# Macaron transformer block (MoE FFN, causal attention, MoE FFN) as one hand-synchronised five-engine kernel

A Trainium2 kernel in raw Bass, reviewed for correctness before it was run.

## The reference

~~~python
import numpy as np
import jax
import jax.numpy as jnp
def _softmax(x, axis=-1):
    return jax.nn.softmax(x, axis=axis)
def _gelu(x):
    return jax.nn.gelu(x, approximate=True)
def _silu(x):
    return jax.nn.silu(x)
def _sigmoid(x):
    return jax.nn.sigmoid(x)
def _layernorm(x, axis=-1, eps=1e-05):
    m = jnp.mean(x, axis=axis, keepdims=True)
    v = jnp.var(x, axis=axis, keepdims=True)
    return (x - m) / jnp.sqrt(v + eps)
def _scatter_add(tgt, idx, src, axis=0):
    return tgt.at[idx].add(src)
def _segment_sum(src, seg, n):
    return jax.ops.segment_sum(src, seg, n)
kernel_name = 'mk_macaron_d1_jaxref_r8_359144'
def setup_inputs(seed: int=0):
    np.random.seed(seed)
    _w = jnp.asarray
    def _L0_attn_setup():
        import jax, jax.numpy as jnp
        import numpy as np
        N_EMBD = 128
        N_HEAD = 16
        HEAD_SIZE = 64
        LN_EPS = 0.001
        key = jax.random.key(seed)
        ks = jax.random.split(key, 7)
        B, S, D, H, E = (4, 256, N_EMBD, N_HEAD, HEAD_SIZE)
        x = jax.random.normal(ks[0], (B, S, D), dtype=jnp.float32)
        scale = 1.0 / np.sqrt(D)
        Wq = jax.random.normal(ks[1], (H, D, E), dtype=jnp.float32) * scale
        Wk = jax.random.normal(ks[2], (H, D, E), dtype=jnp.float32) * scale
        Wv = jax.random.normal(ks[3], (H, D, E), dtype=jnp.float32) * scale
        Wo = jax.random.normal(ks[4], (H * E, D), dtype=jnp.float32) * scale
        gamma = jnp.ones((D,), dtype=jnp.float32)
        beta = jnp.zeros((D,), dtype=jnp.float32)
        return {'x': x, 'Wq': Wq, 'Wk': Wk, 'Wv': Wv, 'Wo': Wo, 'gamma': gamma, 'beta': beta}
    _L0_attn_in = _L0_attn_setup()
    def _L0_ffn_setup():
        import jax, jax.numpy as jnp
        import numpy as np
        D_MODEL = 128
        D_FF = 512
        N_EXPERTS = 8
        TOP_K = 2
        def _ffn(x, w1, b1, w2, b2):
            h = jax.nn.gelu(x @ w1.T + b1)
            return h @ w2.T + b2
        key = jax.random.key(seed)
        ks = jax.random.split(key, 12)
        s = 0.02
        x = jax.random.normal(ks[0], (4, 256, D_MODEL), dtype=jnp.float32)
        shared_w1 = jax.random.normal(ks[1], (D_FF, D_MODEL), dtype=jnp.float32) * s
        shared_b1 = jnp.zeros((D_FF,), dtype=jnp.float32)
        shared_w2 = jax.random.normal(ks[2], (D_MODEL, D_FF), dtype=jnp.float32) * s
        shared_b2 = jnp.zeros((D_MODEL,), dtype=jnp.float32)
        router_w = jax.random.normal(ks[3], (N_EXPERTS, D_MODEL), dtype=jnp.float32) * s
        router_b = jnp.zeros((N_EXPERTS,), dtype=jnp.float32)
        spec_w1 = jax.random.normal(ks[4], (N_EXPERTS, D_FF, D_MODEL), dtype=jnp.float32) * s
        spec_b1 = jnp.zeros((N_EXPERTS, D_FF), dtype=jnp.float32)
        spec_w2 = jax.random.normal(ks[5], (N_EXPERTS, D_MODEL, D_FF), dtype=jnp.float32) * s
        spec_b2 = jnp.zeros((N_EXPERTS, D_MODEL), dtype=jnp.float32)
        return dict(x=x, shared_w1=shared_w1, shared_b1=shared_b1, shared_w2=shared_w2, shared_b2=shared_b2, router_w=router_w, router_b=router_b, spec_w1=spec_w1, spec_b1=spec_b1, spec_w2=spec_w2, spec_b2=spec_b2)
    _L0_ffn_in = _L0_ffn_setup()
    _d = {'L0_attn_x': _L0_attn_in['x'], 'L0_attn_Wq': _L0_attn_in['Wq'], 'L0_attn_Wk': _L0_attn_in['Wk'], 'L0_attn_Wv': _L0_attn_in['Wv'], 'L0_attn_Wo': _L0_attn_in['Wo'], 'L0_attn_gamma': _L0_attn_in['gamma'], 'L0_attn_beta': _L0_attn_in['beta'], 'L0_ffn_shared_w1': _L0_ffn_in['shared_w1'], 'L0_ffn_shared_b1': _L0_ffn_in['shared_b1'], 'L0_ffn_shared_w2': _L0_ffn_in['shared_w2'], 'L0_ffn_shared_b2': _L0_ffn_in['shared_b2'], 'L0_ffn_router_w': _L0_ffn_in['router_w'], 'L0_ffn_router_b': _L0_ffn_in['router_b'], 'L0_ffn_spec_w1': _L0_ffn_in['spec_w1'], 'L0_ffn_spec_b1': _L0_ffn_in['spec_b1'], 'L0_ffn_spec_w2': _L0_ffn_in['spec_w2'], 'L0_ffn_spec_b2': _L0_ffn_in['spec_b2']}
    _x0 = _d['L0_attn_x']
    _d['L0_attn_x'] = jax.random.normal(jax.random.fold_in(jax.random.key(seed), 1), (2, 1024, 128), dtype=_x0.dtype)
    del _x0
    return _d
def reference(L0_attn_x, L0_attn_Wq, L0_attn_Wk, L0_attn_Wv, L0_attn_Wo, L0_attn_gamma, L0_attn_beta, L0_ffn_shared_w1, L0_ffn_shared_b1, L0_ffn_shared_w2, L0_ffn_shared_b2, L0_ffn_router_w, L0_ffn_router_b, L0_ffn_spec_w1, L0_ffn_spec_b1, L0_ffn_spec_w2, L0_ffn_spec_b2):
    def _L0_attn_ref(x, Wq, Wk, Wv, Wo, gamma, beta):
        import jax, jax.numpy as jnp
        import numpy as np
        N_EMBD = 128
        N_HEAD = 16
        HEAD_SIZE = 64
        LN_EPS = 0.001
        B, S, D = x.shape
        H, _, E = Wq.shape
        q = jnp.einsum('bsd,hde->bhse', x, Wq)
        k = jnp.einsum('bsd,hde->bhse', x, Wk)
        v = jnp.einsum('bsd,hde->bhse', x, Wv)
        scores = jnp.einsum('bhse,bhte->bhst', q, k)
        causal = jnp.tril(jnp.ones((S, S), dtype=bool))
        scores = jnp.where(causal, scores / jnp.sqrt(jnp.float32(E)), jnp.float32(-jnp.inf))
        attn = jax.nn.softmax(scores, axis=-1)
        out = jnp.einsum('bhst,bhte->bhse', attn, v)
        heads = out.transpose(0, 2, 1, 3).reshape(B, S, H * E)
        y = x + heads @ Wo
        mu = jnp.mean(y, axis=-1, keepdims=True)
        var = jnp.mean(jnp.square(y - mu), axis=-1, keepdims=True)
        y = (y - mu) * jax.lax.rsqrt(var + LN_EPS) * gamma + beta
        return y
    def _L0_ffn_ref(x, shared_w1, shared_b1, shared_w2, shared_b2, router_w, router_b, spec_w1, spec_b1, spec_w2, spec_b2):
        import jax, jax.numpy as jnp
        import numpy as np
        D_MODEL = 128
        D_FF = 512
        N_EXPERTS = 8
        TOP_K = 2
        def _ffn(x, w1, b1, w2, b2):
            h = jax.nn.gelu(x @ w1.T + b1)
            return h @ w2.T + b2
        B, T, D = x.shape
        xf = x.reshape(-1, D)
        U = xf.shape[0]
        logits = xf @ router_w.T + router_b
        routing = jax.nn.softmax(logits, axis=-1)
        sel_w, sel_idx = jax.lax.top_k(routing, TOP_K)
        sel_w = sel_w / sel_w.sum(axis=-1, keepdims=True)
        comb = jnp.zeros_like(routing).at[jnp.arange(U)[:, None], sel_idx].set(sel_w)
        shared_out = _ffn(xf, shared_w1, shared_b1, shared_w2, shared_b2)
        def body(acc, params):
            w1, b1, w2, b2, we = params
            return (acc + we[:, None] * _ffn(xf, w1, b1, w2, b2), None)
        acc0 = jnp.zeros_like(shared_out)
        acc, _ = jax.lax.scan(body, acc0, (spec_w1, spec_b1, spec_w2, spec_b2, comb.T))
        return (shared_out + acc).reshape(B, T, D)
    x = L0_attn_x
    x = x + 0.5 * _L0_ffn_ref(_layernorm(x, axis=-1), L0_ffn_shared_w1, L0_ffn_shared_b1, L0_ffn_shared_w2, L0_ffn_shared_b2, L0_ffn_router_w, L0_ffn_router_b, L0_ffn_spec_w1, L0_ffn_spec_b1, L0_ffn_spec_w2, L0_ffn_spec_b2)
    x = x + _L0_attn_ref(_layernorm(x, axis=-1), L0_attn_Wq, L0_attn_Wk, L0_attn_Wv, L0_attn_Wo, L0_attn_gamma, L0_attn_beta)
    x = x + 0.5 * _L0_ffn_ref(_layernorm(x, axis=-1), L0_ffn_shared_w1, L0_ffn_shared_b1, L0_ffn_shared_w2, L0_ffn_shared_b2, L0_ffn_router_w, L0_ffn_router_b, L0_ffn_spec_w1, L0_ffn_spec_b1, L0_ffn_spec_w2, L0_ffn_spec_b2)
    return x
_drawn_inputs = setup_inputs
def setup_inputs(seed=0):
    import zlib
    import numpy as np
    out = dict(_drawn_inputs(seed))
    spreads = {'L0_attn_gamma': (1.0, 0.2),
     'L0_attn_beta': (0.0, 0.1),
     'L0_ffn_shared_b1': (0.0, 0.334),
     'L0_ffn_shared_b2': (0.0, 0.1),
     'L0_ffn_router_b': (0.0, 0.1),
     'L0_ffn_spec_b1': (0.0, 0.516),
     'L0_ffn_spec_b2': (0.0, 0.1)}
    factors = {}
    for name, (base, spread) in spreads.items():
        noise = np.random.default_rng([zlib.crc32(name.encode()), seed]).standard_normal(out[name].shape)
        drawn = base * np.exp(spread * noise) if base else spread * noise
        out[name] = jnp.asarray(drawn.astype(out[name].dtype))
    for name, factor in factors.items():
        out[name] = (out[name] * factor).astype(out[name].dtype)
    return out
~~~

## The kernel

A first version; none has passed the check yet.

The kernel computes both half-weighted MoE feed-forward layers and the 16-head causal attention between them without leaving the chip, using raw semaphores on five engine streams. Projections and scores use fp16 high/low splits to keep near-fp32 accuracy, while the router, the down projections and PV stay in fp32. Attention is software-pipelined over 32 (head, batch) items: projection runs three periods ahead, the row-max pass two ahead, and PV one behind, with the steady periods in a hardware loop. Large buffers are shared between phases, such as `stage`/`xT` with `probs` and `hid` with `qsks`.

~~~python
import concourse.bass as bass
from concourse import mybir
from contextlib import ExitStack
def macaron_block_kernel(nc, x, w1s, w1e, w2s, w2e, b1s, b1e, b2s, b2e, rw, rb, wq, wk, wv, wo, gamma, beta, out):
    f32, f16, bf16 = mybir.dt.float32, mybir.dt.float16, mybir.dt.bfloat16
    ALU, ACT, AX = mybir.AluOpType, mybir.ActivationFunctionType, mybir.AxisListType
    P = 128
    D = x.shape[2]
    NT = x.shape[1]
    S = 1024
    NB = NT * P // S
    QT = S // P
    E = wq.shape[2]
    NH = wq.shape[1]
    NEX = w1e.shape[1] + 1
    F = w1e.shape[2]
    FC = F // P
    TB = 4
    NBLK = NT // TB
    BLK = TB * P
    EPS, EPS_Y = 1e-5, 1e-3
    W1_UP = 64.0
    WA_UP = 16.0
    M_UP = 64.0
    NEG = -1e30
    SCALE = float(E) ** -0.5
    NHEADS = NB * NH
    VW = E + 1
    PAIRS = NH * E // P
    KCH = [(j, P * j, 512 - P * j) for j in range(4)] + [(j, 512, 512) for j in range(4)] + \
          [(j, P * j, S - P * j) for j in range(4, QT)]
    NCH = len(KCH)
    POFF = [sum(c[2] for c in KCH[:k]) for k in range(NCH)]
    PW = sum(c[2] for c in KCH)
    KIDX = {(j, 0 if q0 < 512 else 1): k for k, (j, q0, n) in enumerate(KCH)}
    DIAG = [k for k, (j, q0, n) in enumerate(KCH) if q0 == P * j]
    QCH = [(i, 0, P * (i + 1)) for i in range(4)] + \
          [c for i in range(4, QT) for c in ((i, 0, 512), (i, 512, P * (i + 1) - 512))]
    assert len(QCH) == NCH
    BLOCKS = [(i, j) for i in range(QT) for j in range(i + 1)]
    BPS = len(BLOCKS) // NCH
    PROJ_SLOTS = {3: 0, 5: 1, 7: 2, 9: 3}
    T_SLOTS = {1: 0, 3: 1}
    WO_SLOTS = {5: 0, 7: 1}
    V_SLOT = 10
    ctx = ExitStack()
    with ctx:
        def sb(name, shape, dt=f32):
            return ctx.enter_context(nc.sbuf_tensor(name, shape, dt))
        def sem(name):
            return ctx.enter_context(nc.semaphore(name))
        bank = [ctx.enter_context(nc.psum_tensor(f"bank{i}", [P, 512], f32)) for i in range(8)]
        res = sb("res", [P, NT, D])
        acc = sb("acc", [P, NT, D])
        xn = sb("xn", [P, NT, D])
        xh = sb("xh", [P, NT * P], f16)
        xl = sb("xl", [P, NT * P], f16)
        stats = sb("stats", [P, NT, 6])
        mv = sb("mv", [P, NT, 2])
        veps = sb("veps", [P, NT])
        sd = sb("sd", [P, NT])
        rstd = sb("rstd", [P, NT])
        w1h = sb("w1h", [P, NEX * F], f16)
        w1l = sb("w1l", [P, NEX * F], f16)
        w2 = sb("w2", [P, NEX, FC, D])
        b1 = sb("b1", [P, NEX * FC])
        b2 = sb("b2", [NEX, D])
        rw_sb = sb("rw_sb", [P, NEX - 1])
        rb_sb = sb("rb_sb", [P, NEX - 1])
        wqk_h = sb("wqk_h", [P, 2 * NH * 2 * E], f16)
        wqk_l = sb("wqk_l", [P, 2 * NH * 2 * E], f16)
        wqk_h5, wqk_l5 = (w[:, :].rearrange("p (i h r e) -> p i h r e", i=2, h=NH, r=2) for w in (wqk_h, wqk_l))
        wv_h = sb("wv_h", [P, NH * E], f16)
        wv_l = sb("wv_l", [P, NH * E], f16)
        wo_sb = sb("wo_sb", [P, PAIRS, D])
        gam = sb("gam", [P, D])
        bet = sb("bet", [P, D])
        identf = sb("identf", [P, P])
        identh = sb("identh", [P, P], f16)
        identb = sb("identb", [P, P], bf16)
        tri = sb("tri", [P, P], bf16)
        rev = sb("rev", [P, NEX - 1])
        lg = sb("lg", [P, NT, NEX - 1])
        lg2 = sb("lg2", [P, NT, NEX - 1])
        pr = sb("pr", [P, NT, NEX - 1])
        rk = sb("rk", [P, NT, NEX - 1])
        sel = [sb(f"sel{i}", [P, NT, NEX - 1]) for i in range(2)]
        top = [sb(f"top{i}", [P, NT]) for i in range(2)]
        first = sb("first", [P, NT])
        comb = sb("comb", [P, NT, NEX])
        probs = [sb(f"probs{i}", [P, PW]) for i in range(2)]
        qsks = sb("qsks", [P, 8 * S], f16)
        qs = [qsks[:, i * S:(i + 1) * S] for i in range(4)]
        ks = [qsks[:, (4 + i) * S:(5 + i) * S] for i in range(4)]
        qms = sb("qms", [E + 2, 4 * S], f16)
        qm = [qms[:, i * S:(i + 1) * S] for i in range(4)]
        km = [sb(f"km{i}", [E + 2, S], f16) for i in range(4)]
        vals = [sb(f"vals{i}", [P, QT, VW]) for i in range(4)]
        hpair = [sb(f"hpair{i}", [P, QT, 2 * E]) for i in range(NB)]
        hpT = [sb(f"hpT{i}", [P, BLK]) for i in range(2)]
        stage = probs[0][:, 0:NEX * F]
        xT = probs[1][:, 0:NT * P]
        hid = [qsks[:, :].bitcast(f32)[:, i * FC * BLK:(i + 1) * FC * BLK].rearrange("p (c n) -> p c n", c=FC)
               for i in range(2)]
        combT = qms[:, :].bitcast(f32)[0:NEX, :]
        mpart = sb("mpart", [P, QT, 2])
        negm = sb("negm", [P, QT])
        mhl = sb("mhl", [P, 2 * QT], f16)
        mrows = sb("mrows", [2 * QT, P], f16)
        rsum = sb("rsum", [P, 2, TB])
        S_BANK, A_BANK, O_BANK, J_BANK, V_BANK = bank[0:2], bank[2:4], bank[4:6], bank[6], bank[7]
        H_BANK, Y_BANK, R_BANK, T_BANK = bank[0:4], bank[4:6], bank[6], bank[6:8]
        x_in, rw_in, w1_in, w2_in, b_in, wa_in, wo_in = (sem(n) for n in
            ("x_in", "rw_in", "w1_in", "w2_in", "b_in", "wa_in", "wo_in"))
        w1s_in, out_done = sem("w1s_in"), sem("out_done")
        const_ready, whi_ready, wlo_ready = sem("const_ready"), sem("whi_ready"), sem("wlo_ready")
        zeroed = sem("zeroed")
        var_ready, sd_ready, xn_ready = sem("var_ready"), sem("sd_ready"), sem("xn_ready")
        xT_psum, xT_ready, xh_ready, xl_ready = sem("xT_psum"), sem("xT_ready"), sem("xh_ready"), sem("xl_ready")
        lg_psum, lgm_ready, pr_ready, comb_ready = sem("lg_psum"), sem("lgm_ready"), sem("pr_ready"), sem("comb_ready")
        h_psum, hid_ready, y_psum, acc_ready = sem("h_psum"), sem("hid_ready"), sem("y_psum"), sem("acc_ready")
        cT_psum, cT_ready, b2_psum, b2_added, res_ready = (sem(n) for n in
            ("cT_psum", "cT_ready", "b2_psum", "b2_added", "res_ready"))
        v_psum, v_ready = sem("v_psum"), sem("v_ready")
        proj_done, hi_ready, lo_ready, qm_ready = sem("proj_done"), sem("hi_ready"), sem("lo_ready"), sem("qm_ready")
        aux_done, max_done, mhl_ready, mT_psum, mrows_ready, mrow_in = (sem(n) for n in
            ("aux_done", "max_done", "mhl_ready", "mT_psum", "mrows_ready", "mrow_in"))
        main_done, exp_done, mask_done, pv_done, norm_done = (sem(n) for n in
            ("main_done", "exp_done", "mask_done", "pv_done", "norm_done"))
        hT_psum, hT_ready, wo_psum, y_ready = sem("hT_psum"), sem("hT_ready"), sem("wo_psum"), sem("y_ready")
        dve_step, pool_step = sem("dve_step"), sem("pool_step")
        def head_of(it, c):
            return it * 2 + c // 2 if it is not None else c // 2
        def cnt(per, it, c, plus=0):
            return per * c + plus if it is None else it * (4 * per) + (per * c + plus)
        def wait_count(eng, s, v):
            if not isinstance(v, int) or v > 0:
                eng.wait_ge(s, v)
        def pair_cnt(per, it, c, plus=0):
            done = 2 * (c // 4) + (c % 2)
            return per * done + plus if it is None else it * (2 * per) + (per * done + plus)
        def ends_pair(n, it, c):
            return live(n, it, c) and n % 4 >= 2
        def live(n, it, c):
            return it is not None or 0 <= n < NHEADS
        FIRST = 2
        LAST = FIRST + (NHEADS - 3 - FIRST) // 4 * 4 - 1
        def run_periods(eng, period):
            for t in range(-3, FIRST):
                period(None, t)
            with eng.Fori(0, (LAST + 1 - FIRST) // 4) as it:
                for c in range(FIRST, FIRST + 4):
                    period(it, c)
            for t in range(LAST + 1, NHEADS + 2):
                period(None, t)
        block = ctx.enter_context(nc.Block())
        @block.sync
        def _(sp):
            sp.dma_start(res[:, :, :], x).then_inc(x_in, 16)
            sp.dma_start(rw_sb[:, :], rw).then_inc(rw_in, 16)
            sp.dma_start(rb_sb[:, :], rb.partition_broadcast(P)).then_inc(rw_in, 16)
            sp.dma_start(stage[:, 0:F], w1s).then_inc(w1s_in, 16)
            sp.dma_start(stage[:, F:], w1e.rearrange("p e f -> p (e f)")).then_inc(w1_in, 16)
            sp.dma_start(b1[:, 0:FC], b1s).then_inc(b_in, 16)
            sp.dma_start(b1[:, FC:], b1e.rearrange("p e f -> p (e f)")).then_inc(b_in, 16)
            sp.dma_start(b2[0:1, :], b2s).then_inc(b_in, 16)
            sp.dma_start(b2[1:NEX, :], b2e).then_inc(b_in, 16)
            sp.dma_start(w2[:, 0], w2s).then_inc(w2_in, 16)
            sp.dma_start(w2[:, 1:], w2e).then_inc(w2_in, 16)
            sp.dma_start(gam[:, :], gamma.partition_broadcast(P)).then_inc(wo_in, 16)
            sp.dma_start(bet[:, :], beta.partition_broadcast(P)).then_inc(wo_in, 16)
            sp.dma_start(wo_sb[:, :, :], wo).then_inc(wo_in, 16)
            sp.wait_ge(whi_ready, NEX)
            sp.wait_ge(wlo_ready, NEX)
            for i, w in enumerate((wq, wk, wv)):
                sp.dma_start(stage[:, i * NH * E:(i + 1) * NH * E], w.rearrange("p h e -> p (h e)")).then_inc(wa_in, 16)
            def period(it, c):
                if live(c + 1, it, c):
                    sp.wait_ge(mrows_ready, cnt(1, it, c, 2))
                    sp.dma_start(qm[(c + 1) % 4][E:E + 2, :].rearrange("r (i q) -> r i q", i=QT),
                                 mrows[:, :]).then_inc(mrow_in, 16)
            run_periods(sp, period)
            for g in range(NBLK):
                sp.wait_ge(res_ready, 2 * NBLK + g + 1)
                sp.dma_start(out[:, TB * g:TB * (g + 1), :], res[:, TB * g:TB * (g + 1), :]).then_inc(out_done, 16)
            sp.wait_ge(out_done, 16 * NBLK)
        @block.gpsimd
        def _(pool):
            steps = [0]
            def link(ins):
                steps[0] += 1
                ins.then_inc(pool_step, 1)
                pool.wait_ge(pool_step, steps[0])
            for t in (identf, identh, identb):
                link(nc.gpsimd.memset(t[:, :], 0.0))
                link(nc.gpsimd.affine_select(out=t[:, :], in_=t[:, :], compare_op=ALU.not_equal, fill=1.0, base=0,
                                             pattern=[[-1, P]], channel_multiplier=1))
            link(nc.gpsimd.memset(tri[:, :], 0.0))
            link(nc.gpsimd.affine_select(out=tri[:, :], in_=tri[:, :], compare_op=ALU.is_ge, fill=NEG, base=0,
                                         pattern=[[-1, P]], channel_multiplier=1))
            for e in range(NEX - 1):
                link(nc.gpsimd.memset(rev[:, e:e + 1], float(NEX - 1 - e)))
            for i in range(4):
                link(nc.gpsimd.memset(km[i][E:E + 2, :], M_UP))
            nc.gpsimd.memset(mpart[:, :, :], -3e38)
            nc.gpsimd.memset(comb[:, :, 0:1], 1.0)
            for i in range(4):
                nc.gpsimd.memset(vals[i][:, :, E:VW], 1.0)
            nc.gpsimd.memset(acc[:, :, :], 0.0).then_inc(const_ready, 1)
            def period(it, c):
                for k in DIAG:
                    if k == 8 and live(c + 3, it, c):
                        pool.wait_ge(hi_ready, cnt(4, it, c, 14))
                        if live(c, it, c):
                            pool.wait_ge(mask_done, cnt(8, it, c, 4))
                        wait_count(pool, main_done, cnt(NCH, it, c, 0))
                        pool.nop(nofuse=True)
                        nc.gpsimd.tensor_copy(qm[(c + 3) % 4][0:E, :], qs[(c + 3) % 4][0:E, :]).then_inc(qm_ready, 1)
                    if live(c, it, c):
                        if k in (0, 8):
                            v = cnt(1, it, c, 3 if k == 0 else 4)
                            pool.wait_ge(qm_ready, min(v, NHEADS) if it is None else v)
                        pool.wait_ge(exp_done, cnt(NCH, it, c, k + 1))
                        pool.nop(nofuse=True)
                        d = probs[c % 2][:, POFF[k]:POFF[k] + P]
                        nc.gpsimd.affine_select(out=d, in_=d, compare_op=ALU.is_ge, fill=0.0, base=0,
                                                pattern=[[1, P]], channel_multiplier=-1).then_inc(mask_done, 1)
            run_periods(pool, period)
            pool.wait_ge(xn_ready, 3 * NT)
            nc.gpsimd.memset(acc[:, :, :], 0.0).then_inc(zeroed, 1)
        @block.scalar
        def _(act):
            def root(u):
                act.wait_ge(var_ready, u + 1)
                nc.scalar.activation(sd[:, :], veps[:, :], ACT.Sqrt).then_inc(sd_ready, 1)
            def evacuate_transposes(v):
                for g in range(NBLK):
                    act.wait_ge(xT_psum, v * NBLK + g + 1)
                    nc.scalar.copy(xT[:, g * BLK:(g + 1) * BLK], T_BANK[g % 2][:, :]).then_inc(xT_ready, 1)
                    nc.scalar.copy(xh[:, g * BLK:(g + 1) * BLK], T_BANK[g % 2][:, :]).then_inc(xh_ready, 1)
            def ffn(f):
                act.wait_ge(lgm_ready, f + 1)
                nc.scalar.activation(pr[:, :, :], pr[:, :, :], ACT.Exp).then_inc(pr_ready, 1)
                def gelu_step(it, c):
                    e = c // NBLK if it is None else it + c // NBLK
                    for j in range(FC):
                        act.wait_ge(h_psum, cnt(FC, it, c, f * NEX * NBLK * FC + j + 1))
                        wait_count(act, y_psum, cnt(TB, it, c, TB * (f * NEX * NBLK - 1)))
                        act.nop(nofuse=True)
                        nc.scalar.activation(hid[c % 2][:, j, :], H_BANK[j][:, :], ACT.Gelu_apprx_tanh,
                                             bias=b1[:, bass.ds(e * FC + j, 1)],
                                             scale=1.0 / W1_UP).then_inc(hid_ready, 1)
                if f == 0:
                    act.wait_ge(b_in, 64)
                for s in range(2):
                    gelu_step(None, s)
                with act.Fori(0, NEX - 1) as it:
                    for c in range(2, 2 + NBLK):
                        gelu_step(it, c)
                for s in range(NBLK * (NEX - 1) + 2, NBLK * NEX):
                    gelu_step(None, s)
                for g in range(NBLK):
                    act.wait_ge(cT_psum, f * NBLK + g + 1)
                    nc.scalar.copy(combT[:, g * BLK:(g + 1) * BLK], T_BANK[g % 2][0:NEX, :]).then_inc(cT_ready, 1)
            for e in range(NEX):
                act.wait_ge(w1s_in if e == 0 else w1_in, 16)
                nc.scalar.mul(w1h[:, e * F:(e + 1) * F], stage[:, e * F:(e + 1) * F], W1_UP).then_inc(whi_ready, 1)
                if e == 0:
                    root(0)
                    evacuate_transposes(0)
            act.wait_ge(wa_in, 48)
            for i in range(2):
                for r in range(2):
                    src = stage[:, i * NH * E:(i + 1) * NH * E].rearrange("p (h e) -> p h e", e=E)
                    nc.scalar.mul(wqk_h5[:, i, :, r, :], src, WA_UP).then_inc(whi_ready, 1)
            nc.scalar.mul(wv_h[:, :], stage[:, 2 * NH * E:3 * NH * E], WA_UP).then_inc(whi_ready, 1)
            ffn(0)
            root(1)
            evacuate_transposes(1)
            def period(it, c):
                for k in range(NCH):
                    if live(c, it, c):
                        j, q0, n = KCH[k]
                        act.wait_ge(main_done, cnt(NCH, it, c, k + 1))
                        if k == 0:
                            wait_count(act, pv_done, cnt(2, it, c, -2))
                            wait_count(act, mask_done, cnt(8, it, c, -8))
                        nc.scalar.activation(probs[c % 2][:, POFF[k]:POFF[k] + n], S_BANK[k % 2][:, 0:n], ACT.Exp,
                                             scale=SCALE).then_inc(exp_done, 1)
                    if k == 2 and live(c + 1, it, c):
                        act.wait_ge(mT_psum, cnt(1, it, c, 2))
                        wait_count(act, mrow_in, cnt(16, it, c, 16))
                        nc.scalar.copy(mrows[:, :], J_BANK[:, :].bitcast(f16)[0:2 * QT, 0:P]).then_inc(mrows_ready, 1)
                    if k - 1 in PROJ_SLOTS and live(c + 3, it, c):
                        g = PROJ_SLOTS[k - 1]
                        act.wait_ge(proj_done, cnt(4, it, c, 12 + g + 1))
                        dst = (qs if g < 2 else ks)[(c + 3) % 4]
                        nc.scalar.mul(dst[:, 512 * (g % 2):512 * (g % 2) + 512], J_BANK[:, :],
                                      1.0 / WA_UP).then_inc(hi_ready, 1)
                    if k in T_SLOTS and ends_pair(c - 2, it, c):
                        q = T_SLOTS[k]
                        act.wait_ge(hT_psum, pair_cnt(2, it, c - 2, q + 1))
                        wait_count(act, wo_psum, pair_cnt(2, it, c - 2, 0))
                        nc.scalar.copy(hpT[q][:, :], V_BANK[:, :]).then_inc(hT_ready, 1)
                    if k == V_SLOT and live(c + 1, it, c):
                        act.wait_ge(v_psum, cnt(1, it, c, 2))
                        nc.scalar.mul(vals[(c + 1) % 4][:, :, 0:E], V_BANK[:, :].rearrange("p (t e) -> p t e", e=E),
                                      1.0 / WA_UP).then_inc(v_ready, 1)
            run_periods(act, period)
            root(2)
            root(3)
            evacuate_transposes(2)
            ffn(1)
        @block.vector
        def _(dve):
            steps = [0]
            def link(ins):
                steps[0] += 1
                ins.then_inc(dve_step, 1)
                dve.wait_ge(dve_step, steps[0])
            def norm(u, src, eps):
                for t in range(NT):
                    last = nc.vector.bn_stats(stats[:, t, :], src[:, t, :])
                link(last)
                for t in range(NT):
                    last = nc.vector.bn_aggr(mv[:, t, :], stats[:, t, :])
                link(last)
                nc.vector.tensor_scalar(veps[:, :], mv[:, :, 1], eps, None, ALU.add).then_inc(var_ready, 1)
                dve.wait_ge(sd_ready, u + 1)
                link(nc.vector.reciprocal(rstd[:, :], sd[:, :]))
                for t in range(NT):
                    nc.vector.tensor_scalar(xn[:, t, :], src[:, t, :], mv[:, t, 0:1], rstd[:, t:t + 1],
                                            ALU.subtract, ALU.mult).then_inc(xn_ready, 1)
            def low_parts(v):
                for g in range(NBLK):
                    dve.wait_ge(xh_ready, v * NBLK + g + 1)
                    cols = slice(g * BLK, (g + 1) * BLK)
                    nc.vector.tensor_tensor(xl[:, cols], xT[:, cols], xh[:, cols], ALU.subtract).then_inc(xl_ready, 1)
            def over(t):
                return t[:, :].unsqueeze(2).to_broadcast([P, NT, NEX - 1])
            def pick(i, src):
                link(nc.vector.tensor_reduce(top[i][:, :], src, AX.X, ALU.max))
                link(nc.vector.tensor_tensor(rk[:, :, :], src, over(top[i]), ALU.is_equal))
                rv = rev[:, :].unsqueeze(1).to_broadcast([P, NT, NEX - 1])
                link(nc.vector.tensor_tensor(rk[:, :, :], rk[:, :, :], rv, ALU.mult))
                link(nc.vector.tensor_reduce(first[:, :], rk[:, :, :], AX.X, ALU.max))
                link(nc.vector.tensor_tensor(sel[i][:, :, :], rk[:, :, :], over(first), ALU.is_equal))
            def router(f):
                dve.wait_ge(lg_psum, f + 1)
                rbv = rb_sb[:, :].unsqueeze(1).to_broadcast([P, NT, NEX - 1])
                link(nc.vector.tensor_tensor(lg[:, :, :], R_BANK[:, 0:NT * (NEX - 1)].rearrange("p (t e) -> p t e", t=NT),
                                             rbv, ALU.add))
                pick(0, lg[:, :, :])
                nc.vector.tensor_tensor(pr[:, :, :], lg[:, :, :], over(top[0]), ALU.subtract).then_inc(lgm_ready, 1)
                link(nc.vector.scalar_tensor_tensor(lg2[:, :, :].rearrange("p t e -> p (t e)"),
                                                    sel[0][:, :, :].rearrange("p t e -> p (t e)"), NEG,
                                                    lg[:, :, :].rearrange("p t e -> p (t e)"), ALU.mult, ALU.add))
                pick(1, lg2[:, :, :])
                link(nc.vector.tensor_tensor(sel[0][:, :, :], sel[0][:, :, :], sel[1][:, :, :], ALU.add))
                dve.wait_ge(pr_ready, f + 1)
                link(nc.vector.tensor_tensor(lg2[:, :, :], pr[:, :, :], sel[0][:, :, :], ALU.mult))
                link(nc.vector.tensor_reduce(first[:, :], lg2[:, :, :], AX.X, ALU.add))
                link(nc.vector.reciprocal(top[1][:, :], first[:, :]))
                nc.vector.tensor_tensor(comb[:, :, 1:NEX], lg2[:, :, :], over(top[1]), ALU.mult).then_inc(comb_ready, 1)
            def ffn(f):
                router(f)
                dve.wait_ge(comb_ready, f + 1)
                base = f * NEX * NBLK
                def combine_step(it, c):
                    e = c // NBLK if it is None else it + c // NBLK
                    for j in range(TB):
                        t = TB * (c % NBLK) + j
                        if j == 0:
                            dve.wait_ge(y_psum, cnt(TB, it, c, TB * (base + 1)))
                        if c >= NBLK:
                            dve.wait_ge(acc_ready, cnt(TB, it, c, TB * base + j + 1 - TB * NBLK))
                        nc.vector.scalar_tensor_tensor(acc[:, t, :], Y_BANK[c % 2][:, j * P:(j + 1) * P],
                                                       comb[:, t, bass.ds(e, 1)], acc[:, t, :],
                                                       ALU.mult, ALU.add).then_inc(acc_ready, 1)
                if f == 1:
                    dve.wait_ge(zeroed, 1)
                for s in range(NBLK):
                    combine_step(None, s)
                with dve.Fori(0, NEX - 1) as it:
                    for c in range(NBLK, 2 * NBLK):
                        combine_step(it, c)
                dve.wait_ge(acc_ready, TB * (base + NEX * NBLK))
                for g in range(NBLK):
                    dve.wait_ge(b2_psum, f * NBLK + g + 1)
                    av = acc[:, TB * g:TB * (g + 1), :].rearrange("p t d -> p (t d)")
                    rv = res[:, TB * g:TB * (g + 1), :].rearrange("p t d -> p (t d)")
                    ins = nc.vector.tensor_tensor(av, H_BANK[g][:, :], av, ALU.add)
                    ins.then_inc(b2_added, 1)
                    dve.wait_ge(b2_added, f * NBLK + g + 1)
                    ins = nc.vector.scalar_tensor_tensor(rv, av, 0.5, rv, ALU.mult, ALU.add)
                    ins.then_inc(res_ready, 1)
                dve.wait_ge(res_ready, (2 * f + 1) * NBLK)
            dve.wait_ge(const_ready, 1)
            dve.wait_ge(x_in, 16)
            norm(0, res, EPS)
            def split_w1(e):
                dve.wait_ge(whi_ready, e + 1)
                cols = slice(e * F, (e + 1) * F)
                nc.vector.scalar_tensor_tensor(w1l[:, cols], stage[:, cols], W1_UP, w1h[:, cols],
                                               ALU.mult, ALU.subtract).then_inc(wlo_ready, 1)
            split_w1(0)
            low_parts(0)
            dve.wait_ge(rw_in, 32)
            for e in range(1, NEX):
                split_w1(e)
            for i in range(2):
                for r in range(2):
                    dve.wait_ge(whi_ready, NEX + 2 * i + r + 1)
                    src = stage[:, i * NH * E:(i + 1) * NH * E].rearrange("p (h e) -> p h e", e=E)
                    nc.vector.scalar_tensor_tensor(wqk_l5[:, i, :, r, :], src, WA_UP, wqk_h5[:, i, :, r, :],
                                                   ALU.mult, ALU.subtract).then_inc(wlo_ready, 1)
            dve.wait_ge(whi_ready, NEX + 5)
            nc.vector.scalar_tensor_tensor(wv_l[:, :], stage[:, 2 * NH * E:3 * NH * E], WA_UP, wv_h[:, :],
                                           ALU.mult, ALU.subtract).then_inc(wlo_ready, 1)
            ffn(0)
            norm(1, res, EPS)
            low_parts(1)
            dve.wait_ge(xn_ready, 2 * NT)
            link(nc.vector.tensor_copy(acc[:, :, :], xn[:, :, :]))
            def period(it, c):
                for k in range(NCH):
                    if live(c + 2, it, c):
                        i, k0, n = QCH[k]
                        dve.wait_ge(aux_done, cnt(NCH, it, c, 2 * NCH + k + 1))
                        if k == 0:
                            wait_count(dve, mhl_ready, cnt(3, it, c, 4))
                        nc.vector.tensor_reduce(mpart[:, i, k0 // 512:k0 // 512 + 1], A_BANK[k % 2][:, 0:n], AX.X,
                                                ALU.max).then_inc(max_done, 1)
                    if k - 1 in PROJ_SLOTS and live(c + 3, it, c):
                        g = PROJ_SLOTS[k - 1]
                        b = (c + 3) % 4
                        cols = slice(512 * (g % 2), 512 * (g % 2) + 512)
                        dve.wait_ge(hi_ready, cnt(4, it, c, 12 + g + 1))
                        if g < 2:
                            nc.vector.scalar_tensor_tensor(qs[b][E:P, cols], J_BANK[E:P, :], 1.0 / WA_UP, qs[b][E:P, cols],
                                                           ALU.mult, ALU.subtract).then_inc(lo_ready, 1)
                        else:
                            nc.vector.scalar_tensor_tensor(km[b][0:E, cols], J_BANK[0:E, :], 1.0 / WA_UP, ks[b][0:E, cols],
                                                           ALU.mult, ALU.subtract).then_inc(lo_ready, 1)
                    if k in (4, 11) and live(c - 1, it, c):
                        q = k // 11
                        dve.wait_ge(pv_done, cnt(2, it, c, -2 + q + 1))
                        o = O_BANK[q][:, 0:TB * VW].rearrange("p (i e) -> p i e", e=VW)
                        nc.vector.reciprocal(rsum[:, q, :], o[:, :, E]).then_inc(norm_done, 1)
                        dve.wait_ge(norm_done, cnt(4, it, c, -4 + 2 * q + 1))
                        half = slice(E * ((c - 1) // 2 % 2), E * ((c - 1) // 2 % 2) + E)
                        nc.vector.tensor_tensor(hpair[(c - 1) % 2][:, TB * q:TB * (q + 1), half], o[:, :, 0:E],
                                                rsum[:, q, :].unsqueeze(2).to_broadcast([P, TB, E]),
                                                ALU.mult).then_inc(norm_done, 1)
                    if k in WO_SLOTS and ends_pair(c - 2, it, c):
                        q = WO_SLOTS[k]
                        dve.wait_ge(wo_psum, pair_cnt(2, it, c - 2, q + 1))
                        wait_count(dve, y_ready, pair_cnt(2, it, c - 2, q))
                        t0 = QT * (c % 2) + TB * q
                        yv = acc[:, t0:t0 + TB, :].rearrange("p t d -> p (t d)")
                        nc.vector.tensor_tensor(yv, V_BANK[:, :], yv, ALU.add).then_inc(y_ready, 1)
                if live(c + 2, it, c):
                    dve.wait_ge(max_done, cnt(NCH, it, c, 3 * NCH))
                    wait_count(dve, mT_psum, cnt(1, it, c, 2))
                    nc.vector.tensor_reduce(negm[:, :], mpart[:, :, :], AX.X, ALU.max, negate=True).then_inc(mhl_ready, 1)
                    dve.wait_ge(mhl_ready, cnt(3, it, c, 7))
                    nc.vector.tensor_scalar(mhl[:, 0:QT], negm[:, :], 1.0 / M_UP, None, ALU.mult).then_inc(mhl_ready, 1)
                    dve.wait_ge(mhl_ready, cnt(3, it, c, 8))
                    nc.vector.scalar_tensor_tensor(mhl[:, QT:2 * QT], negm[:, :], 1.0 / M_UP, mhl[:, 0:QT],
                                                   ALU.mult, ALU.subtract).then_inc(mhl_ready, 1)
            run_periods(dve, period)
            dve.wait_ge(y_ready, 2 * NHEADS // 2)
            norm(2, acc, EPS_Y)
            dve.wait_ge(xn_ready, 3 * NT)
            dve.wait_ge(wo_in, 48)
            for t in range(NT):
                last = nc.vector.tensor_tensor(xn[:, t, :], xn[:, t, :], gam[:, :], ALU.mult)
            link(last)
            for t in range(NT):
                last = nc.vector.tensor_tensor(xn[:, t, :], xn[:, t, :], bet[:, :], ALU.add)
            link(last)
            for t in range(NT):
                last = nc.vector.tensor_tensor(res[:, t, :], res[:, t, :], xn[:, t, :], ALU.add)
                if t % TB == TB - 1:
                    last.then_inc(res_ready, 1)
            dve.wait_ge(res_ready, 2 * NBLK)
            norm(3, res, EPS)
            low_parts(2)
            ffn(1)
        @block.tensor
        def _(pe):
            def transposes(v, u):
                for g in range(NBLK):
                    if g >= 2:
                        pe.wait_ge(xh_ready, v * NBLK + g - 1)
                    for j in range(TB):
                        t = TB * g + j
                        pe.wait_ge(xn_ready, u * NT + t + 1)
                        last = nc.tensor.transpose(T_BANK[g % 2][:, j * P:(j + 1) * P], xn[:, t, :], identf[:, :])
                    last.then_inc(xT_psum, 1)
            def ffn(f, v):
                base = f * NEX * NBLK
                pe.wait_ge(xT_ready, (v + 1) * NBLK)
                pe.wait_ge(xh_ready, (v + 1) * NBLK)
                for t in range(NT):
                    last = nc.tensor.matmul(R_BANK[:, t * (NEX - 1):(t + 1) * (NEX - 1)], xT[:, t * P:(t + 1) * P],
                                            rw_sb[:, :], start=True, stop=True)
                last.then_inc(lg_psum, 1)
                def up(it, c, j):
                    e = c // NBLK if it is None else it + c // NBLK
                    wait_count(pe, hid_ready, cnt(FC, it, c, FC * (base - 1) + j + 1))
                    tok = slice((c % NBLK) * BLK, (c % NBLK + 1) * BLK)
                    wcol = bass.ds(e * F + j * P, P)
                    nc.tensor.matmul(H_BANK[j][:, :], w1h[:, wcol], xh[:, tok], start=True, stop=False)
                    nc.tensor.matmul(H_BANK[j][:, :], w1h[:, wcol], xl[:, tok], start=False, stop=False)
                    nc.tensor.matmul(H_BANK[j][:, :], w1l[:, wcol], xh[:, tok], start=False,
                                     stop=True).then_inc(h_psum, 1)
                def down(it, c, j):
                    e = c // NBLK if it is None else it + c // NBLK
                    if j == 0:
                        wait_count(pe, acc_ready, cnt(TB, it, c, TB * (base - 1)))
                        pe.wait_ge(hid_ready, cnt(FC, it, c, FC * (base + 1)))
                    for k in range(FC):
                        last = nc.tensor.matmul(Y_BANK[c % 2][:, j * P:(j + 1) * P], hid[c % 2][:, k, j * P:(j + 1) * P],
                                                w2[:, bass.ds(e, 1), k, :], start=(k == 0), stop=(k == FC - 1))
                    last.then_inc(y_psum, 1)
                pe.wait_ge(xl_ready, (v + 1) * NBLK)
                if f == 0:
                    pe.wait_ge(wlo_ready, NEX)
                    pe.wait_ge(w2_in, 32)
                for j in range(FC):
                    up(None, 0, j)
                for j in range(FC):
                    up(None, 1, j)
                    down(None, 0, j)
                with pe.Fori(0, NEX - 1) as it:
                    for c in range(2, 2 + NBLK):
                        for j in range(FC):
                            up(it, c, j)
                            down(it, c - 1, j)
                for s in range(NBLK * (NEX - 1) + 2, NBLK * NEX):
                    for j in range(FC):
                        up(None, s, j)
                        down(None, s - 1, j)
                for j in range(TB):
                    down(None, NBLK * NEX - 1, j)
                pe.wait_ge(comb_ready, f + 1)
                if f == 0:
                    pe.wait_ge(b_in, 64)
                for g in range(NBLK):
                    if g >= 2:
                        pe.wait_ge(cT_ready, f * NBLK + g - 1)
                    for j in range(TB):
                        last = nc.tensor.transpose(T_BANK[g % 2][0:NEX, j * P:(j + 1) * P], comb[:, TB * g + j, :], identf[:, :])
                    last.then_inc(cT_psum, 1)
                pe.wait_ge(hid_ready, FC * (base + NEX * NBLK))
                for g in range(NBLK):
                    pe.wait_ge(cT_ready, f * NBLK + g + 1)
                    for j in range(TB):
                        t = TB * g + j
                        last = nc.tensor.matmul(H_BANK[g][:, j * P:(j + 1) * P], combT[:, t * P:(t + 1) * P], b2[:, :],
                                                start=True, stop=True)
                    last.then_inc(b2_psum, 1)
            pe.wait_ge(const_ready, 1)
            pe.wait_ge(rw_in, 32)
            transposes(0, 0)
            ffn(0, 0)
            transposes(1, 1)
            pe.wait_ge(xl_ready, 2 * NBLK)
            pe.wait_ge(wlo_ready, NEX + 5)
            pe.wait_ge(b2_added, NBLK)
            pe.wait_ge(wo_in, 48)
            def period(it, c):
                m = c - 1
                waited = set()
                for k in range(NCH):
                    if live(c, it, c):
                        j, q0, n = KCH[k]
                        b = c % 4
                        if k == 0:
                            pe.wait_ge(lo_ready, cnt(4, it, c, 4))
                            pe.wait_ge(qm_ready, cnt(1, it, c, 1))
                            pe.wait_ge(mrow_in, cnt(16, it, c, 16))
                        wait_count(pe, exp_done, cnt(NCH, it, c, k - 1))
                        dst, keys = S_BANK[k % 2][:, 0:n], slice(j * P, (j + 1) * P)
                        nc.tensor.matmul(dst, ks[b][:, keys], qs[b][:, q0:q0 + n], start=True, stop=False)
                        nc.tensor.matmul(dst, km[b][:, keys], qm[b][:, q0:q0 + n], start=False,
                                         stop=True).then_inc(main_done, 1)
                    if live(c + 2, it, c):
                        i, k0, n = QCH[k]
                        b = (c + 2) % 4
                        if k == 0:
                            pe.wait_ge(lo_ready, cnt(4, it, c, 12))
                        wait_count(pe, max_done, cnt(NCH, it, c, 2 * NCH + k - 1))
                        diag = k0 + n == P * (i + 1)
                        last = nc.tensor.matmul(A_BANK[k % 2][:, 0:n], qs[b][:, i * P:(i + 1) * P], ks[b][:, k0:k0 + n],
                                                start=True, stop=not diag)
                        if diag:
                            last = nc.tensor.matmul(A_BANK[k % 2][:, n - P:n], identb[:, :], tri[:, :],
                                                    start=False, stop=True)
                        last.then_inc(aux_done, 1)
                    if k == 1 and live(c + 1, it, c):
                        v = cnt(4, it, c, 12)
                        pe.wait_ge(lo_ready, min(v, 4 * NHEADS) if it is None else v)
                        pe.wait_ge(mhl_ready, cnt(3, it, c, 6))
                        nc.tensor.transpose(J_BANK[:, :].bitcast(f16)[0:2 * QT, 0:P], mhl[:, :],
                                            identh[:, :]).then_inc(mT_psum, 1)
                    if k in PROJ_SLOTS and live(c + 3, it, c):
                        g = PROJ_SLOTS[k]
                        wait_count(pe, lo_ready, cnt(4, it, c, 12 + g))
                        if g == 0:
                            wait_count(pe, mrows_ready, cnt(1, it, c, 2))
                        wcol = bass.ds(head_of(it, c + 3) * P + (g // 2) * NH * P, P)
                        t0 = ((c + 3) % 2) * S + 512 * (g % 2)
                        nc.tensor.matmul(J_BANK[:, :], wqk_h[:, wcol], xh[:, t0:t0 + 512], start=True, stop=False)
                        nc.tensor.matmul(J_BANK[:, :], wqk_h[:, wcol], xl[:, t0:t0 + 512], start=False, stop=False)
                        nc.tensor.matmul(J_BANK[:, :], wqk_l[:, wcol], xh[:, t0:t0 + 512], start=False,
                                         stop=True).then_inc(proj_done, 1)
                    if k in T_SLOTS and ends_pair(c - 2, it, c):
                        q = T_SLOTS[k]
                        if q == 0:
                            pe.wait_ge(norm_done, cnt(4, it, c, -4))
                            v = cnt(1, it, c, 1)
                            pe.wait_ge(v_ready, min(v, NHEADS) if it is None else v)
                        else:
                            pe.wait_ge(hT_ready, pair_cnt(2, it, c - 2, 1))
                        for j in range(TB):
                            last = nc.tensor.transpose(V_BANK[:, j * P:(j + 1) * P], hpair[c % 2][:, TB * q + j, :],
                                                       identf[:, :])
                        last.then_inc(hT_psum, 1)
                    if k in WO_SLOTS and ends_pair(c - 2, it, c):
                        q = WO_SLOTS[k]
                        pe.wait_ge(hT_ready, pair_cnt(2, it, c - 2, 2))
                        if q == 1:
                            pe.wait_ge(y_ready, pair_cnt(2, it, c - 2, 1))
                        pair = (c - 2) // 4 if it is None else it + (c - 2) // 4
                        for j in range(TB):
                            last = nc.tensor.matmul(V_BANK[:, j * P:(j + 1) * P], hpT[q][:, j * P:(j + 1) * P],
                                                    wo_sb[:, bass.ds(pair, 1), :], start=True, stop=True)
                        last.then_inc(wo_psum, 1)
                    if k == V_SLOT and live(c + 1, it, c):
                        if ends_pair(c - 2, it, c):
                            pe.wait_ge(y_ready, pair_cnt(2, it, c - 2, 2))
                        wait_count(pe, v_ready, cnt(1, it, c, 1))
                        wv = bass.ds(head_of(it, c + 1) * E, E)
                        for j in range(QT):
                            tok = slice(((c + 1) % 2) * S + j * P, ((c + 1) % 2) * S + (j + 1) * P)
                            dst = V_BANK[:, j * E:(j + 1) * E]
                            nc.tensor.matmul(dst, xh[:, tok], wv_h[:, wv], start=True, stop=False)
                            nc.tensor.matmul(dst, xh[:, tok], wv_l[:, wv], start=False, stop=False)
                            last = nc.tensor.matmul(dst, xl[:, tok], wv_h[:, wv], start=False, stop=True)
                        last.then_inc(v_psum, 1)
                    if live(m, it, c):
                        for i, j in BLOCKS[BPS * k:BPS * (k + 1)]:
                            q = i // TB
                            if (i, j) == (0, 0):
                                pe.wait_ge(v_ready, cnt(1, it, c, 0))
                            if j == 0 and i % TB == 0:
                                wait_count(pe, norm_done, cnt(4, it, c, -8 + 2 * q + 2))
                            ch = KIDX[(j, q)]
                            if i == j:
                                pe.wait_ge(mask_done, cnt(8, it, c, -8 + i + 1))
                            elif ch not in waited:
                                pe.wait_ge(exp_done, cnt(NCH, it, c, -NCH + ch + 1))
                            waited.add(ch)
                            p0 = POFF[ch] + i * P - KCH[ch][1]
                            last = nc.tensor.matmul(O_BANK[q][:, (i % TB) * VW:(i % TB + 1) * VW],
                                                    probs[m % 2][:, p0:p0 + P],
                                                    vals[m % 4][:, j, :],
                                                    start=(j == 0), stop=(j == i))
                            if i == j and i % TB == TB - 1:
                                last.then_inc(pv_done, 1)
            run_periods(pe, period)
            transposes(2, 3)
            ffn(1, 2)
def kernel(L0_attn_x, L0_attn_Wq, L0_attn_Wk, L0_attn_Wv, L0_attn_Wo, L0_attn_gamma, L0_attn_beta,
           L0_ffn_shared_w1, L0_ffn_shared_b1, L0_ffn_shared_w2, L0_ffn_shared_b2, L0_ffn_router_w, L0_ffn_router_b,
           L0_ffn_spec_w1, L0_ffn_spec_b1, L0_ffn_spec_w2, L0_ffn_spec_b2):
    import numpy as np
    import concourse.bacc as bacc
    from concourse.bass_utils import run_bass_kernel_spmd
    P = 128
    B, S, D = L0_attn_x.shape
    NEX, F, _ = L0_ffn_spec_w1.shape
    NT, FC = B * S // P, F // P
    laid = {
        "x": L0_attn_x.reshape(NT, P, D).transpose(1, 0, 2),
        "w1s": L0_ffn_shared_w1.T,
        "w1e": L0_ffn_spec_w1.transpose(2, 0, 1),
        "w2s": L0_ffn_shared_w2.T.reshape(FC, P, D).transpose(1, 0, 2),
        "w2e": L0_ffn_spec_w2.transpose(2, 0, 1).reshape(FC, P, NEX, D).transpose(1, 2, 0, 3),
        "b1s": L0_ffn_shared_b1.reshape(FC, P).T,
        "b1e": L0_ffn_spec_b1.reshape(NEX, FC, P).transpose(2, 0, 1),
        "b2s": L0_ffn_shared_b2.reshape(1, D),
        "b2e": L0_ffn_spec_b2,
        "rw": L0_ffn_router_w.T,
        "rb": L0_ffn_router_b,
        "wq": L0_attn_Wq.transpose(1, 0, 2),
        "wk": L0_attn_Wk.transpose(1, 0, 2),
        "wv": L0_attn_Wv.transpose(1, 0, 2),
        "wo": L0_attn_Wo.reshape(-1, P, D).transpose(1, 0, 2),
        "gamma": L0_attn_gamma,
        "beta": L0_attn_beta,
    }
    nc = bacc.Bacc("TRN2", target_bir_lowering=False, num_devices=1)
    arrays = {n: np.ascontiguousarray(a) for n, a in laid.items()}
    args = [nc.dram_tensor(n, a.shape, mybir.dt.from_np(a.dtype), kind="ExternalInput").ap() for n, a in arrays.items()]
    out = nc.dram_tensor("out", (P, NT, D), mybir.dt.float32, kind="ExternalOutput").ap()
    macaron_block_kernel(nc, *args, out)
    r = run_bass_kernel_spmd(nc, [arrays], core_ids=[0])
    y = r.results[0]["out"]
    return y.transpose(1, 0, 2).reshape(B, S, D)
~~~

## The check

The check is the build for the chip, then a run in the instruction-level simulator with its race detector on. The run must end, and the outputs must be finite and agree with the reference within bounds. The ways it can end:

A. it passes
B. a data race: two accesses to the same memory (SBUF, PSUM or DRAM) that nothing orders, a PSUM bank conflict among them
C. a semaphore race: a wait that different increments can meet, or an increment or clear that is not ordered with a wait and can change what the wait sees
D. deadlock or hang: instructions wait on each other for ever, whether the build finds the cycle, the simulator stops, or the run times out
E. NaN or inf turns up in an output or on the way
F. wrong values: finite, but they differ from the reference by more than the check allows
G. a read of memory that was never written or still holds another tile's data, or an access out of bounds
H. the build refuses the kernel: no space, an operand or instruction that the hardware rules do not allow, or a check of the builder such as low-precision accumulation
I. the chip stops the program with an error

## The review, before the run

**Space.** The SBUF tensors sum to about 192,500 bytes per partition, under the roughly 208 KiB usable. The eight PSUM tensors take one bank each. `stage` needs 9·512 = 4608 columns, and `PW` = 1280+2048+1280 = 4608.

**Loop split.** `LAST` = 25, so the loop covers periods 2..25 in six trips. There `c+3` reaches 28 and `c-2` starts at 0, so `live` returning true is right. The tail is 26..33.

**FFN counts.**
- `up` waits for `hid_ready` ≥ 4(base+s−1)+j+1, which frees `H_BANK[j]`.
- Gelu waits for `y_psum` ≥ 4(base+s−1), so step s−2 has left `hid[c%2]`.
- `down` waits for `acc_ready` ≥ 4(base+s−1), which frees `Y_BANK[c%2]`.
- The combine waits for the same token block four steps earlier.
- In the second FFN base = 36 continues every count. `acc` is cleared after `xn_ready` ≥ 48 and gated by `zeroed`.

**Attention PSUM.**
- `S_BANK` and `A_BANK`: chunk k waits for the read of chunk k−2.
- `O_BANK[q]`: PV waits for `norm_done` ≥ 4(c−2)+2q+2.
- `J_BANK`: the max transpose waits for all four `lo_ready` of item c+2. The next projection waits for `mrows_ready` ≥ c+2. DVE reads only after `hi_ready`, so ACT and DVE never share the bank.
- `V_BANK`: value projection, two transposes, two output projections and the next value projection are chained by `v_ready`, `hT_ready` and `y_ready`.

The Trainium skill's "PSUM — Partial Sum Buffer" says a start clears the written-bits of the whole bank on the 32-partition quadrants it writes. Every multi-matmul group sharing a bank runs to completion before the next starts, so no partial sum is lost.

**Attention SBUF reuse.**
- `probs[c%2]`: exp waits for `pv_done` ≥ 2(c−1) and `mask_done` ≥ 8(c−1).
- `qm`: Pool waits for `main_done` ≥ 12c.
- `mrows`: ACT waits for `mrow_in` ≥ 16(c+1), so one row DMA is in flight at a time.
- `mpart`: `mhl_ready` ≥ 3c+4 covers the previous negated max.
- `hpair`: the old pair is transposed before DVE's `wo_psum` wait, one period before the half is rewritten.
- Phase changes: PE waits for `xl_ready` 8, `wlo_ready` 14 and `b2_added` 4 before attention, covering `xT`, `stage` and the H banks.

**Semaphores.** Each has one incrementing engine or DMA queue. Where several DMAs in flight at once share one, waits use the total: 32, 48 or 64.

**Deadlock.** Walking periods −3..1, a steady period and 30..33 gives no cycle. Projection g+1 needs the low part of g, which DVE issues one slot later. The `min(v, NHEADS)` and `min(v, 4 * NHEADS)` caps handle the tail. `y_ready` ends at 32, as the final wait asks.

**Numerics.** `qs·ks` gives (q_hi+q_lo)·k_hi; `km·qm` adds k_lo·q_hi and minus the row max. An inexact max cancels in softmax. Future keys in diagonal blocks are exponentiated before masking, but scaled differences stay far below overflow. Unwritten `mpart` slots hold −3e38. Top-2 weights renormalise as in the reference, and the epsilons match.

**Uninitialised reads.** The ones columns of `vals`, the `M_UP` rows of `km` and column 0 of `comb` precede `const_ready`. That signal sits only on the last Pool memset, so it relies on Pool completing in order. The Trainium skill's "GPSIMD Engine Reference" has completion wait for all eight cores, and each core runs in order, so this holds.

**Least trust.** The max-row DMA writes `qm[...][E:E+2, :]`, viewed as (2, 8, 128), from `mrows` of shape (16, 128). Element order matches, but the builder must accept unequal shapes. Second is the diagonal aux chunk: `stop=True` comes only on its last 128 columns, while DVE reads all n. The hardware ignores stop, so only a strict builder or simulator would object.

Chances: A 0.61, B 0.11, C 0.03, D 0.06, E 0.02, F 0.06, G 0.03, H 0.07, I 0.01.

Forecast: A

## The result

The version passed the check.

## Why

The run passed, so the build accepted the kernel, the race detector found nothing and the values were within bounds. No earlier try and no run with a wait removed is shown. The reasons below come from the code, and each "would have" is not run.

**Loop and counts.** `LAST` is 25, so the `Fori` covers periods 2 to 25 in six trips. With `it`, `cnt` adds `it * (4 * per)`, which equals four periods of increments. All buffer indices use modulus 2 or 4, so they do not change between trips. The tail needs caps: in period 33 the first transpose asks for `cnt(1, it, c, 1)`, which is 34, while `v_ready` ends at 32. `min(v, NHEADS)` prevents a hang there.

**Banks 6 and 7.**
- `J_BANK` carries the max transpose and four projection chunks per period. The transpose waits for `lo_ready` of 4c+12, which is all four low parts through item c+2. The first projection waits for `mrows_ready` of c+2, and each later one waits for one more `lo_ready`.
- DVE reads the bank only after `hi_ready`, which comes from ACT's own read. Starting DVE on `proj_done` instead would have let two engines read one bank at once.
- `V_BANK` passes through `v_ready`, `hT_ready`, two `y_ready` counts and the next `v_psum` in the same way.

**Accumulation.** A start clears the written-bits of the whole bank on the 32-partition quadrants it writes. In `O_BANK`, `BLOCKS` runs i outermost and j inside, so each column group is finished before the next one starts. With j outermost, each new group's start would have cleared the bits of unfinished groups, and their later matmuls would have overwritten the partial sums.

**Probabilities.** The exponentials write `probs[c % 2]` after `pv_done` of 2(c−1), so item c−2 has been consumed. PV waits for `mask_done` of 8(c−1)+i+1 on a diagonal block. Off the diagonal it waits for the chunk's `exp_done`, unless an earlier wait in that period covered the chunk.

**Max rows.** ACT rewrites `mrows` only after `mrow_in` of 16(c+1). One row DMA is therefore in flight, and its count cannot be filled by a later one. The DMA pairs `(16, 128)` with `(2, 8, 128)` in the same element order: rows 0–7 are the high parts and rows 8–15 the low parts.

**Shared storage.**
- `hid` lies in `qsks`. The first attention write to `qs` waits for `proj_done`, which follows every `down` of the first FFN in the PE stream.
- `combT` lies in `qms`. Pool's first copy into `qm` waits for `hi_ready` of 2, behind the same PE order and so behind the bias matmuls.
- `stage` and `xT` lie in `probs`. PE waits for `wlo_ready` of NEX+5 and `xl_ready` of 8 before any score.
- `pe.wait_ge(b2_added, NBLK)` states that banks 0 to 3 are free for the scores. By the code it is redundant: `transposes(1, 1)` already waits for `xn_ready` from `norm(1)`, which DVE issues after its own waits for `b2_added`. That chain keeps the score and max matmuls away from DVE's read of the bias sums.

**Weight DMAs.** `w1s` has its own `w1s_in`. On a semaphore shared with `w1e`, a wait for 16 could have been met partly by increments of the other transfer.

**Numerics.** The scores are (q_hi+q_lo)·k_hi + q_hi·k_lo, so of the four products of the split only low-by-low is dropped. The subtracted maximum is the same for every key of a query, so its inexactness cancels. The attention residual starts from the normalised input (`tensor_copy(acc, xn)`), as in the reference.

**Not settled.** The error margin, the behaviour on other seeds, and which other waits are redundant are not shown. The pass shows that the early `stop=False` group on the aux diagonal and the unequal DMA shapes were tolerated by this build and simulator.

## On a chip

The Trainium skill's "ScalarE: Activation LUTs" reports `exp` off by up to 165 ULP on the chip and a loose budget for `sqrt`. From the code, a router near-tie decided by `is_equal` on the maximum could choose another expert after a tiny error. No chip run is shown, so timing and error on hardware are unknown.

## The review in hindsight

The forecast was right. What decided it was working the reuse waits out as formulas in c, for example `mhl_ready` ≥ 3c+4 for `mpart` and `norm_done` ≥ 4(c−2)+2q+2 for `O_BANK[q]`, and then checking that the loop ends at period 25 and that the caps cover the tail.

Both places it trusted least were accepted: the max-row DMA with unequal shapes, and the aux group that stops only on its last 128 columns.

It has two real gaps. Its phase-change line covers "`xT`, `stage` and the H banks" and leaves out `hid` in `qsks` and `combT` in `qms`, although the kernel's description names the first. Those are held by PE order through `proj_done` and `hi_ready`, and the review shows neither. For `qm` it gives only Pool's `main_done` wait, which protects rows 0 to E−1; the two max rows, written by DMA, depend on the `mT_psum` to `mrows_ready` chain instead. The deadlock paragraph also reports a walk without showing its counts, so a reader cannot check it from the text.

## What to carry to other kernels

In a hand-synchronised pipeline, write each reuse wait as a formula in the item number, and check it in the prologue, the loop and the drained tail, where a wait may ask for more increments than will ever come. For storage viewed under several names, list every alias and find the completion semaphore that separates the phases, directly or through an engine whose instructions complete in order. Where several groups share one PSUM bank and quadrant, check that each finishes before another group's start clears the written-bits. Give each DMA whose completion is awaited on its own a semaphore of its own, or keep only one in flight.
